# Two-slot scratch output for the masked row-max reductions in the attention score phase

A Trainium2 kernel in raw Bass, reviewed for correctness before it was run.

## The reference

~~~python
import numpy as np
import jax
import jax.numpy as jnp
def _softmax(x, axis=-1):
    return jax.nn.softmax(x, axis=axis)
def _gelu(x):
    return jax.nn.gelu(x, approximate=True)
def _silu(x):
    return jax.nn.silu(x)
def _sigmoid(x):
    return jax.nn.sigmoid(x)
def _layernorm(x, axis=-1, eps=1e-05):
    m = jnp.mean(x, axis=axis, keepdims=True)
    v = jnp.var(x, axis=axis, keepdims=True)
    return (x - m) / jnp.sqrt(v + eps)
def _scatter_add(tgt, idx, src, axis=0):
    return tgt.at[idx].add(src)
def _segment_sum(src, seg, n):
    return jax.ops.segment_sum(src, seg, n)
kernel_name = 'mk_macaron_d1_jaxref_r8_ef791e'
def setup_inputs(seed: int=0):
    np.random.seed(seed)
    _w = jnp.asarray
    def _L0_attn_setup():
        import jax, jax.numpy as jnp
        import numpy as np
        B, S, D = (4, 256, 128)
        H = 16
        HS = D // H
        SCALE = HS ** 0.5
        key = jax.random.key(seed)
        ks = jax.random.split(key, 9)
        std = 1.0 / np.sqrt(D)
        def lin(kw, kb, fan_in, fan_out):
            w = jax.random.uniform(kw, (fan_in, fan_out), minval=-std, maxval=std, dtype=jnp.float32)
            b = jax.random.uniform(kb, (fan_out,), minval=-std, maxval=std, dtype=jnp.float32)
            return (w, b)
        Wq, bq = lin(ks[0], ks[1], D, D)
        Wk, bk = lin(ks[2], ks[3], D, D)
        Wv, bv = lin(ks[4], ks[5], D, D)
        Wm, bm = lin(ks[6], ks[7], D, D)
        x = jax.random.normal(ks[8], (B, S, D), dtype=jnp.float32)
        return {'x': x, 'Wq': Wq, 'bq': bq, 'Wk': Wk, 'bk': bk, 'Wv': Wv, 'bv': bv, 'Wm': Wm, 'bm': bm}
    _L0_attn_in = _L0_attn_setup()
    def _L0_ffn_setup():
        import jax, jax.numpy as jnp
        import numpy as np
        DIM = 128
        MOE_HID = 64
        SHARED_HID = 256
        N_EXPERTS = 16
        TOP_K = 2
        NORM_TOPK_PROB = True
        key = jax.random.key(seed)
        ks = jax.random.split(key, 9)
        s = 0.02
        x = jax.random.normal(ks[0], (2, 128, DIM), dtype=jnp.float32)
        Wg = jax.random.normal(ks[1], (N_EXPERTS, DIM), dtype=jnp.float32) * s
        We_gate = jax.random.normal(ks[2], (N_EXPERTS, MOE_HID, DIM), dtype=jnp.float32) * s
        We_up = jax.random.normal(ks[3], (N_EXPERTS, MOE_HID, DIM), dtype=jnp.float32) * s
        We_down = jax.random.normal(ks[4], (N_EXPERTS, DIM, MOE_HID), dtype=jnp.float32) * s
        Ws_gate = jax.random.normal(ks[5], (SHARED_HID, DIM), dtype=jnp.float32) * s
        Ws_up = jax.random.normal(ks[6], (SHARED_HID, DIM), dtype=jnp.float32) * s
        Ws_down = jax.random.normal(ks[7], (DIM, SHARED_HID), dtype=jnp.float32) * s
        Wsg = jax.random.normal(ks[8], (1, DIM), dtype=jnp.float32) * s
        return {'x': x, 'Wg': Wg, 'We_gate': We_gate, 'We_up': We_up, 'We_down': We_down, 'Ws_gate': Ws_gate, 'Ws_up': Ws_up, 'Ws_down': Ws_down, 'Wsg': Wsg}
    _L0_ffn_in = _L0_ffn_setup()
    _d = {'L0_attn_x': _L0_attn_in['x'], 'L0_attn_Wq': _L0_attn_in['Wq'], 'L0_attn_bq': _L0_attn_in['bq'], 'L0_attn_Wk': _L0_attn_in['Wk'], 'L0_attn_bk': _L0_attn_in['bk'], 'L0_attn_Wv': _L0_attn_in['Wv'], 'L0_attn_bv': _L0_attn_in['bv'], 'L0_attn_Wm': _L0_attn_in['Wm'], 'L0_attn_bm': _L0_attn_in['bm'], 'L0_ffn_Wg': _L0_ffn_in['Wg'], 'L0_ffn_We_gate': _L0_ffn_in['We_gate'], 'L0_ffn_We_up': _L0_ffn_in['We_up'], 'L0_ffn_We_down': _L0_ffn_in['We_down'], 'L0_ffn_Ws_gate': _L0_ffn_in['Ws_gate'], 'L0_ffn_Ws_up': _L0_ffn_in['Ws_up'], 'L0_ffn_Ws_down': _L0_ffn_in['Ws_down'], 'L0_ffn_Wsg': _L0_ffn_in['Wsg']}
    _x0 = _d['L0_attn_x']
    _d['L0_attn_x'] = jax.random.normal(jax.random.fold_in(jax.random.key(seed), 1), (2, 1024, 128), dtype=_x0.dtype)
    del _x0
    return _d
def reference(L0_attn_x, L0_attn_Wq, L0_attn_bq, L0_attn_Wk, L0_attn_bk, L0_attn_Wv, L0_attn_bv, L0_attn_Wm, L0_attn_bm, L0_ffn_Wg, L0_ffn_We_gate, L0_ffn_We_up, L0_ffn_We_down, L0_ffn_Ws_gate, L0_ffn_Ws_up, L0_ffn_Ws_down, L0_ffn_Wsg):
    def _L0_attn_ref(x, Wq, bq, Wk, bk, Wv, bv, Wm, bm):
        import jax, jax.numpy as jnp
        import numpy as np
        B, S, D = (4, 256, 128)
        H = 16
        HS = D // H
        SCALE = HS ** 0.5
        bs, seq, _ = x.shape
        def heads(w, b):
            return (x @ w + b).reshape(bs, seq, H, HS).transpose(0, 2, 1, 3)
        q = heads(Wq, bq)
        k = heads(Wk, bk)
        v = heads(Wv, bv)
        scores = jnp.einsum('bhqd,bhkd->bhqk', q, k) / SCALE
        causal_mask = jnp.arange(seq)[None, :] > jnp.arange(seq)[:, None]
        scores = jnp.where(causal_mask, jnp.float32(-1000000000000.0), scores)
        probs = jax.nn.softmax(scores, axis=-1)
        attn = jnp.einsum('bhqk,bhkd->bhqd', probs, v)
        attn = attn.transpose(0, 2, 1, 3).reshape(bs, seq, H * HS)
        return attn @ Wm + bm
    def _L0_ffn_ref(x, Wg, We_gate, We_up, We_down, Ws_gate, Ws_up, Ws_down, Wsg):
        import jax, jax.numpy as jnp
        import numpy as np
        DIM = 128
        MOE_HID = 64
        SHARED_HID = 256
        N_EXPERTS = 16
        TOP_K = 2
        NORM_TOPK_PROB = True
        B, S, D = x.shape
        xt = x.reshape(-1, D)
        gates = jax.nn.softmax(xt @ Wg.T, axis=-1)
        scores, inds = jax.lax.top_k(gates, TOP_K)
        if NORM_TOPK_PROB:
            scores = scores / jnp.sum(scores, axis=-1, keepdims=True)
        g = jnp.einsum('td,ehd->teh', xt, We_gate)
        u = jnp.einsum('td,ehd->teh', xt, We_up)
        h = jax.nn.silu(g) * u
        y_all = jnp.einsum('teh,edh->ted', h, We_down)
        y_sel = jnp.take_along_axis(y_all, inds[:, :, None], axis=1)
        y = jnp.sum(y_sel * scores[:, :, None], axis=1)
        shared = jax.nn.silu(xt @ Ws_gate.T) * (xt @ Ws_up.T) @ Ws_down.T
        y = y + jax.nn.sigmoid(xt @ Wsg.T) * shared
        return y.reshape(B, S, D)
    x = L0_attn_x
    x = x + 0.5 * _L0_ffn_ref(_layernorm(x, axis=-1), L0_ffn_Wg, L0_ffn_We_gate, L0_ffn_We_up, L0_ffn_We_down, L0_ffn_Ws_gate, L0_ffn_Ws_up, L0_ffn_Ws_down, L0_ffn_Wsg)
    x = x + _L0_attn_ref(_layernorm(x, axis=-1), L0_attn_Wq, L0_attn_bq, L0_attn_Wk, L0_attn_bk, L0_attn_Wv, L0_attn_bv, L0_attn_Wm, L0_attn_bm)
    x = x + 0.5 * _L0_ffn_ref(_layernorm(x, axis=-1), L0_ffn_Wg, L0_ffn_We_gate, L0_ffn_We_up, L0_ffn_We_down, L0_ffn_Ws_gate, L0_ffn_Ws_up, L0_ffn_Ws_down, L0_ffn_Wsg)
    return x
_drawn_inputs = setup_inputs
def setup_inputs(seed=0):
    import zlib
    import numpy as np
    out = dict(_drawn_inputs(seed))
    spreads = {}
    factors = {'L0_attn_Wq': 4.286,
     'L0_attn_bq': 8.0,
     'L0_attn_Wk': 4.276,
     'L0_attn_bk': 8.0,
     'L0_ffn_Wg': 8.0,
     'L0_ffn_We_gate': 8.0,
     'L0_ffn_We_up': 8.0,
     'L0_ffn_We_down': 8.0,
     'L0_ffn_Ws_gate': 8.0,
     'L0_ffn_Ws_up': 8.0,
     'L0_ffn_Ws_down': 8.0,
     'L0_ffn_Wsg': 8.0}
    for name, (base, spread) in spreads.items():
        noise = np.random.default_rng([zlib.crc32(name.encode()), seed]).standard_normal(out[name].shape)
        drawn = base * np.exp(spread * noise) if base else spread * noise
        out[name] = jnp.asarray(drawn.astype(out[name].dtype))
    for name, factor in factors.items():
        out[name] = (out[name] * factor).astype(out[name].dtype)
    return out
~~~

## The kernel before

This version failed with a data race:

~~~text
RaceCondition: Single-core race (core 0)
WRITE(junk) without proper synchronization with prior op WRITE(junk) which is DVE instruction #265, but this WRITE is only synchronized with DVE instructions through #264.
Prior Instruction I-5083 : DVE TENSOR_TENSOR_REDUCE_ADD_MAX wait:S[a_psum]>=1 out=[dt.bfloat16@junk_set:[[512, 128], [1, 128]], dt.float32@mmx_set:[[64, 128], [1, 1]]] in=[dt.float32@ps_set+2048:[[4096, 128], [1, 128]], dt.float32@mask_set+384:[[512, 128], [1, 128]], -300000000000000000000000000000000000000, 1] isa_opcode=174 verify=True op_name=TENSOR_TENSOR_REDUCE_ADD_MAX rd1_en=True subdim=0 shape=CustomDveShape.TTSS imm2=0.0 row=1 perf_max=0 stateful=False 
Current Instruction I-5085 : DVE TENSOR_TENSOR_REDUCE_ADD_MAX wait:S[a_psum]>=2 out=[dt.bfloat16@junk_set:[[512, 128], [1, 128]], dt.float32@mmx_set+4:[[64, 128], [1, 1]]] in=[dt.float32@ps_set+2560:[[4096, 128], [1, 128]], dt.float32@mask_set+384:[[512, 128], [1, 128]], -300000000000000000000000000000000000000, 1] isa_opcode=174 verify=True op_name=TENSOR_TENSOR_REDUCE_ADD_MAX rd1_en=True subdim=0 shape=CustomDveShape.TTSS imm2=0.0 row=1 perf_max=0 stateful=False 
~~~

~~~python
import concourse.bass as bass
from concourse import mybir
from contextlib import ExitStack
F32 = mybir.dt.float32
BF16 = mybir.dt.bfloat16
U32 = mybir.dt.uint32
ALU = mybir.AluOpType
ACT = mybir.ActivationFunctionType
AX = mybir.AxisListType
P = 128
D = 128
B, S = 2, 1024
T = B * S
NT = T // P
CH = 512
TC = CH // P
NCH = T // CH
E, MH, SH = 16, 64, 256
EH = E * MH + SH
NF = EH // P
NR = E + 1
H, HS = 16, 8
SCALE = HS ** -0.5
NQ = 4
HQ = H // NQ
TB = S // P
CB = S // CH
ROWS = 9 * HS
SHIFT = ROWS
VC = 32
EPS = 1e-5
BIG = -1e30
HALF0 = [(0, h, i, 0) for i in range(TC) for h in range(HQ)]
HALF1 = [(1, h, i, p) for i in range(TC) for h in range(HQ) for p in range(2)]
TURNS = HALF0 + HALF1[:2] + ["max0"] + HALF1[2:] + ["max1"]
NTURN = len(TURNS)
LAST_MAX0 = 16
LAST_MAX1 = NTURN - 1
UNITS = [(cc, j) for cc in range(CB) for j in range(TC * (cc + 1))]
NU = len(UNITS)
NPB = 3
def unit_shape(cc, j):
    q0 = max(CH * cc, P * j)
    return q0, CH * (cc + 1) - q0, P * j >= CH * cc
def macaron(nc, x_in, w_gate, w_up, w_down, w_route, Wq, bq, Wk, bk, Wv, bv, Wm, bm, out):
    ctx = ExitStack()
    with ctx:
        def sb(name, shape, dt=F32):
            return ctx.enter_context(nc.sbuf_tensor(name, shape, dt))
        def sem(name):
            return ctx.enter_context(nc.semaphore(name))
        x = sb("x", [P, NT, D])
        wg = sb("wg", [P, NF, P])
        wu = sb("wu", [P, NF, P])
        wd = sb("wd", [P, NF, D])
        wr = sb("wr", [P, NR])
        wq = sb("wq", [P, P])
        wk = sb("wk", [P, P])
        wv = sb("wv", [P, P])
        wm = sb("wm", [P, P])
        bqk = sb("bqk", [P, 2])
        bqs = sb("bqs", [P, 1])
        bvb = sb("bvb", [P, P])
        bmr = sb("bmr", [1, P])
        ones_row = sb("ones_row", [1, P])
        ident = sb("ident", [P, P])
        identb = sb("identb", [P, P], BF16)
        sel = sb("sel", [3 * NR, NF, P], BF16)
        iota_e = sb("iota_e", [P, E])
        neg_half = sb("neg_half", [P, TC])
        mask = sb("mask", [P, CH])
        st = sb("st", [P, TC, 6])
        mv = sb("mv", [P, TC, 2])
        ve = sb("ve", [P, TC])
        rstd = sb("rstd", [P, TC])
        xn = sb("xn", [P, TC, D])
        xT = sb("xT", [P, NCH, CH])
        xTa = xT[:, 0:CB, :]
        lgT = sb("lgT", [NR, CH])
        lg = sb("lg", [P, TC, NR])
        mx8 = sb("mx8", [P, TC, 8])
        ix8 = sb("ix8", [P, TC, 8], U32)
        ixf = sb("ixf", [P, TC, 2])
        dz = sb("dz", [P, 2, TC])
        th = sb("th", [P, 2, TC])
        rw = sb("rw", [P, 3, TC])
        e1 = sb("e1", [P, TC, E])
        e2 = sb("e2", [P, TC, E])
        cf = sb("cf", [P, TC, NR])
        cr = sb("cr", [P, TC, NR])
        cp = sb("cp", [P, TC, 3, NR], BF16)
        cT = sb("cT", [3 * NR, NCH, CH], BF16)
        sg = sb("sg", [P, 2, CH])
        su = sb("su", [P, 2, CH])
        hh = sb("hh", [P, 2, CH])
        yT = sb("yT", [P, CH])
        qf = sb("qf", [P, 2, CH])
        qr = sb("qr", [P, 2, CH])
        qp = sb("qp", [P, 2, 3, CH], BF16)
        Qs = sb("Qs", [P, NQ, HQ, S], BF16)
        Ks = sb("Ks", [P, NQ, HQ, S], BF16)
        zrow = sb("zrow", [2, S], BF16)
        Vs = sb("Vs", [P, TB, H, VC])
        junk = sb("junk", [P, CH], BF16)
        mmx = sb("mmx", [P, 2, 2, HQ, TC])
        m2 = sb("m2", [P, 2, HQ, TC, 2])
        srow = sb("srow", [HQ * TC, 2, 2, P], BF16)
        pr = sb("pr", [P, NPB, HQ, CH])
        oT = sb("oT", [P, NQ, S])
        rec = sb("rec", [P, 2, H])
        at = sb("at", [P, 2, P])
        atT = sb("atT", [P, 2, P])
        ps = ctx.enter_context(nc.psum_tensor("ps", [P, 8, CH], F32))
        parts = nc.dram_tensor("parts", [2, 3, P, T], BF16, kind="Internal").ap()
        out_v = out.rearrange("(n p) d -> p n d", p=P)
        x_loaded = [sem(f"x_loaded{c}") for c in range(NCH)]
        ffn_w_loaded = sem("ffn_w_loaded")
        attn_w_loaded = sem("attn_w_loaded")
        const_step = sem("const_step")
        const_done = sem("const_done")
        pads_done = sem("pads_done")
        vstep = sem("vstep")
        out_stored = sem("out_stored")
        FFN_SEMS = ("ve_ready", "pow_done", "xn_ready", "xT_psum", "xT_ready", "lgT_psum", "lgT_ready",
                    "lg_psum", "lg_read", "dz_ready", "th_ready", "cp_ready", "cT_psum", "cT_ready",
                    "g_psum", "uc_psum", "sg_ready", "su_done", "h_ready", "h_used",
                    "yT_ready", "yb_psum", "y_added")
        ffn_sems = [{n: sem(f"{n}{k}") for n in FFN_SEMS} for k in range(2)]
        bqs_ready = sem("bqs_ready")
        aq_ve, aq_pow, aq_xn = sem("aq_ve"), sem("aq_pow"), sem("aq_xn")
        aq_xT_psum, aq_xT = sem("aq_xT_psum"), sem("aq_xT")
        qk_psum, v_psum = sem("qk_psum"), sem("v_psum")
        part0_ready, rest_ready = sem("part0_ready"), sem("rest_ready")
        part1_ready, part2_ready = sem("part1_ready"), sem("part2_ready")
        v_ready = sem("v_ready")
        parts_stored = sem("parts_stored")
        stack_loaded = [sem(f"stack_loaded{n}") for n in range(NQ)]
        shift_loaded = [sem(f"shift_loaded{h}") for h in range(2)]
        a_psum, a_done, max1_ready = sem("a_psum"), sem("a_done"), sem("max1_ready")
        st_psum, exp_done, p_masked, pv_done = sem("st_psum"), sem("exp_done"), sem("p_masked"), sem("pv_done")
        o_ready = sem("o_ready")
        ot_psum, at_done, atT_psum, atT_ready = sem("ot_psum"), sem("at_done"), sem("atT_psum"), sem("atT_ready")
        mo_psum, xa_added = sem("mo_psum"), sem("xa_added")
        blk = ctx.enter_context(nc.Block())
        def ge(eng, s, v):
            if not isinstance(v, int) or v > 0:
                eng.wait_ge(s, v)
        def tiles(c):
            return bass.ds(c * TC, TC)
        @blk.sync
        def _(sp):
            x_v = x_in.rearrange("(n p) d -> p n d", p=P)
            sp.dma_start(x[:, 0:TC, :], x_v[:, 0:TC, :]).then_inc(x_loaded[0], 16)
            sp.dma_start(wr[:], w_route).then_inc(ffn_w_loaded, 16)
            sp.dma_start(wg[:], w_gate.rearrange("d (f p) -> d f p", p=P)).then_inc(ffn_w_loaded, 16)
            sp.dma_start(wu[:], w_up.rearrange("d (f p) -> d f p", p=P)).then_inc(ffn_w_loaded, 16)
            sp.dma_start(wd[:], w_down.rearrange("(f p) d -> p f d", p=P)).then_inc(ffn_w_loaded, 16)
            for c in range(1, NCH):
                sp.dma_start(x[:, c * TC:(c + 1) * TC, :], x_v[:, c * TC:(c + 1) * TC, :]).then_inc(x_loaded[c], 16)
            for w, src in ((wq, Wq), (wk, Wk), (wv, Wv), (wm, Wm)):
                sp.dma_start(w[:], src).then_inc(attn_w_loaded, 16)
            sp.dma_start(bqk[:, 0:1], bq.rearrange("(p a) -> p a", a=1)).then_inc(attn_w_loaded, 16)
            sp.dma_start(bqk[:, 1:2], bk.rearrange("(p a) -> p a", a=1)).then_inc(attn_w_loaded, 16)
            sp.dma_start(bvb[:], bv.rearrange("(a p) -> a p", a=1).broadcast_to([P, P])).then_inc(attn_w_loaded, 16)
            sp.dma_start(bmr[:], bm.rearrange("(a p) -> a p", a=1)).then_inc(attn_w_loaded, 16)
            sp.wait_ge(pads_done, 1)
            def batch(b):
                for cc in range(CB):
                    sp.wait_ge(part2_ready, b * CB + cc + 1)
                    for s in range(2):
                        sp.dma_start(parts[s, :, :, bass.ds(b * S + cc * CH, CH)].rearrange("a p t -> p a t"),
                                     qp[:, s, :, :]).then_inc(parts_stored, 16)
                sp.wait_ge(parts_stored, (b + 1) * CB * 32)
                for n in range(NQ):
                    rows = slice(n * HQ * HS, (n + 1) * HQ * HS)
                    for a in range(3):
                        for a2 in range(3):
                            r0 = (a * 3 + a2) * HS
                            for s, part, dst in ((0, a, Qs), (1, a2, Ks)):
                                sp.dma_start(dst[r0:r0 + HS, n, :, :],
                                             parts[s, part, rows, bass.ds(b * S, S)]
                                             .rearrange("(h d) t -> d h t", d=HS)).then_inc(stack_loaded[n], 16)
                    sp.dma_start(Qs[SHIFT:SHIFT + 2, n, :, :], zrow[:].unsqueeze(1).broadcast_to([2, HQ, S])).then_inc(stack_loaded[n], 16)
                for n in range(NQ):
                    for half in range(2):
                        turn = TURNS.index(f"max{half}")
                        sp.wait_ge(a_done, (b * NQ + n) * NTURN + turn + 1)
                        for part in range(2):
                            for h in range(HQ):
                                sp.dma_start(Qs[SHIFT + part:SHIFT + part + 1, n, h, half * CH:(half + 1) * CH],
                                             srow[h * TC:(h + 1) * TC, half, part, :]).then_inc(shift_loaded[half], 16)
            loop(sp, 0, B, batch)
            for c in range(NCH):
                sp.wait_ge(ffn_sems[1]["y_added"], c + 1)
                sp.dma_start(out_v[:, c * TC:(c + 1) * TC, :], x[:, c * TC:(c + 1) * TC, :]).then_inc(out_stored, 16)
            sp.wait_ge(out_stored, NCH * 16)
        @blk.gpsimd
        def _(pool):
            done = [0]
            def step(ins):
                done[0] += 1
                ins.then_inc(const_step, 1)
                pool.wait_ge(const_step, done[0])
            pool.memset(ones_row[:], 1.0)
            pool.memset(neg_half[:], -0.5)
            pool.memset(ident[:], 0.0)
            pool.memset(mask[:], 0.0)
            step(pool.memset(sel[:], 0.0))
            pool.affine_select(out=ident[:], in_=ident[:], compare_op=ALU.not_equal, fill=1.0, base=0,
                               pattern=[[-1, P]], channel_multiplier=1)
            last = mask[:, CH - P:CH]
            pool.affine_select(out=last, in_=last, compare_op=ALU.is_ge, fill=BIG, base=0,
                               pattern=[[-1, P]], channel_multiplier=1)
            routed = sel[:, 0:E * MH // P, :].rearrange("r f (s m) -> r f s m", m=MH)
            shared = sel[:, E * MH // P:NF, :]
            for part in range(3):
                pool.affine_select(out=routed, in_=routed, compare_op=ALU.not_equal, fill=1.0, base=-NR * part,
                                   pattern=[[-P // MH, E * MH // P], [-1, P // MH], [0, MH]], channel_multiplier=1)
                step(pool.affine_select(out=shared, in_=shared, compare_op=ALU.not_equal, fill=1.0,
                                        base=-NR * part - E, pattern=[[0, SH // P], [0, P]], channel_multiplier=1))
            step(pool.iota(iota_e[:], pattern=[[1, E]], base=0, channel_multiplier=0, allow_small_or_imprecise_dtypes=True))
            pool.tensor_copy(identb[:], ident[:]).then_inc(const_done, 1)
            def inv_sqrt(ready, done, n):
                pool.wait_ge(ready, n)
                pool.tensor_tensor(rstd[:], ve[:], neg_half[:], ALU.pow).then_inc(done, 1)
            for c in range(NCH):
                inv_sqrt(ffn_sems[0]["ve_ready"], ffn_sems[0]["pow_done"], c + 1)
            pool.wait_ge(ffn_sems[0]["pow_done"], NCH)
            step(pool.memset(Qs[64:P, :, :, :], 0.0))
            step(pool.memset(Ks[64:P, :, :, :], 1.0))
            pool.memset(zrow[:], 0.0)
            step(pool.memset(Vs[:], 0.0))
            pool.memset(Vs[:, :, :, HS:HS + 1], 1.0).then_inc(pads_done, 1)
            def batch(b):
                for cc in range(CB):
                    inv_sqrt(aq_ve, aq_pow, b * CB + cc + 1)
                diag = 0
                for n in range(NQ):
                    for u, (cc, j) in enumerate(UNITS):
                        if unit_shape(cc, j)[2]:
                            U = n * NU + u
                            diag += 1
                            pool.wait_ge(exp_done, (b * NQ * NU + U + 1) * 2)
                            v = pr[:, U % NPB, :, 0:P]
                            pool.affine_select(out=v, in_=v, compare_op=ALU.is_ge, fill=0.0, base=0,
                                               pattern=[[0, HQ], [1, P]], channel_multiplier=-1).then_inc(p_masked, 1)
            loop(pool, 0, B, batch)
            for c in range(NCH):
                inv_sqrt(ffn_sems[1]["ve_ready"], ffn_sems[1]["pow_done"], c + 1)
        @blk.scalar
        def _(act):
            def ffn(s):
                def body(c, first, last):
                    for f in range(NF):
                        g = c * NF + f
                        act.wait_ge(s["g_psum"], g + 1)
                        ge(act, s["su_done"], g - 1)
                        act.activation(sg[:, f % 2, :], ps[:, f % 2, :], ACT.Silu).then_inc(s["sg_ready"], 1)
                        if f == 2 and not first:
                            evac_y(c - 1)
                        if f == 3 and not last:
                            evac_xT(c + 1)
                        if f == 4 and not last:
                            evac_lgT(c + 1)
                        if f == 7 and not last:
                            tanh(c + 1)
                    if not last:
                        evac_cT(c + 1)
                def evac_xT(c):
                    act.wait_ge(s["xT_psum"], c + 1)
                    act.activation(xT[:, c, :], ps[:, 7, :], ACT.Copy).then_inc(s["xT_ready"], 1)
                def evac_lgT(c):
                    act.wait_ge(s["lgT_psum"], c + 1)
                    act.activation(lgT[:], ps[0:NR, 7, :], ACT.Copy).then_inc(s["lgT_ready"], 1)
                def tanh(c):
                    act.wait_ge(s["dz_ready"], c + 1)
                    act.activation(th[:], dz[:], ACT.Tanh, scale=0.5).then_inc(s["th_ready"], 1)
                def evac_cT(c):
                    act.wait_ge(s["cT_psum"], c + 1)
                    act.activation(cT[:, c, :],
                                   ps[0:3 * NR, 7, 0:CH // 2].bitcast(BF16), ACT.Copy).then_inc(s["cT_ready"], 1)
                def evac_y(c):
                    act.wait_ge(s["h_used"], (c + 1) * NF)
                    ge(act, s["yb_psum"], c)
                    act.activation(yT[:], ps[:, 6, :], ACT.Copy).then_inc(s["yT_ready"], 1)
                evac_xT(0)
                evac_lgT(0)
                tanh(0)
                evac_cT(0)
                body(0, True, False)
                loop(act, 1, NCH - 1, lambda c: body(c, False, False))
                body(NCH - 1, False, True)
                evac_y(NCH - 1)
            def batch(b):
                for cc in range(CB):
                    n = b * CB + cc
                    act.wait_ge(aq_xT_psum, n + 1)
                    act.activation(xTa[:, cc, :], ps[:, 4 * cc, :], ACT.Copy).then_inc(aq_xT, 1)
                    act.wait_ge(qk_psum, n + 1)
                    ge(act, part2_ready, n)
                    ge(act, parts_stored, n * 32)
                    for s, (bias, scale) in enumerate(((bqs[:, 0:1], SCALE), (bqk[:, 1:2], 1.0))):
                        act.activation(qf[:, s, :], ps[:, 4 * cc + 1 + s, :], ACT.Identity, bias=bias, scale=scale)
                        ins = act.activation(qp[:, s, 0, :], ps[:, 4 * cc + 1 + s, :], ACT.Identity, bias=bias, scale=scale)
                    ins.then_inc(part0_ready, 1)
                    act.wait_ge(rest_ready, n + 1)
                    act.activation(qp[:, :, 1, :], qr[:], ACT.Copy).then_inc(part1_ready, 1)
                for U in range(NQ * NU):
                    n, (cc, j) = U // NU, UNITS[U % NU]
                    w = unit_shape(cc, j)[1]
                    for hp in range(2):
                        k = (b * NQ * NU + U) * 2 + hp
                        act.wait_ge(st_psum, k + 1)
                        if hp == 0:
                            ge(act, pv_done, b * NQ * NU + U - NPB + 1 if U >= NPB else b * NQ * NU)
                        act.activation(pr[:, U % NPB, 2 * hp:2 * hp + 2, 0:w], ps[:, 2 * hp:2 * hp + 2, 0:w],
                                       ACT.Exp).then_inc(exp_done, 1)
                    if U % NU == 4 or (U % NU == 0 and U > 0):
                        evac_o(b, n * 2 - (1 if U % NU == 0 else 0))
                evac_o(b, 2 * NQ - 1)
                for i in range(TB):
                    m = b * TB + i
                    act.wait_ge(atT_psum, m + 1)
                    ge(act, mo_psum, m - 1 if i else b * TB)
                    act.activation(atT[:, i % 2, :], ps[:, 2 + i % 2, 0:P], ACT.Copy).then_inc(atT_ready, 1)
            def evac_o(b, k):
                n, cc = k // 2, k % 2
                act.wait_ge(pv_done, (b * NQ + n) * NU + (TC if cc == 0 else NU))
                act.activation(oT[:, n, cc * CH:(cc + 1) * CH], ps[:, 6 + cc, :], ACT.Copy).then_inc(o_ready, 1)
            act.wait_ge(attn_w_loaded, 8 * 16)
            act.mul(bqs[:], bqk[:, 0:1], SCALE).then_inc(bqs_ready, 1)
            ffn(ffn_sems[0])
            act.wait_ge(bqs_ready, 1)
            loop(act, 0, B, batch)
            ffn(ffn_sems[1])
        @blk.tensor
        def _(pe):
            def ffn(s):
                def turn_x(c):
                    pe.wait_ge(s["xn_ready"], c + 1)
                    for t in range(TC):
                        mm_ = pe.transpose(ps[:, 7, t * P:(t + 1) * P], xn[:, t, :], ident[:])
                    mm_.then_inc(s["xT_psum"], 1)
                def logits(c):
                    pe.wait_ge(s["xT_ready"], c + 1)
                    pe.matmul(ps[0:NR, 7, :], wr[:], xT[:, c, :], start=True, stop=True).then_inc(s["lgT_psum"], 1)
                def turn_logits(c):
                    pe.wait_ge(s["lgT_ready"], c + 1)
                    for t in range(TC):
                        mm_ = pe.transpose(ps[:, 7, t * NR:(t + 1) * NR], lgT[:, t * P:(t + 1) * P], ident[0:NR, 0:NR])
                    mm_.then_inc(s["lg_psum"], 1)
                def turn_weights(c):
                    pe.wait_ge(s["cp_ready"], c + 1)
                    for t in range(TC):
                        mm_ = pe.transpose(ps[0:3 * NR, 7, 0:CH // 2].bitcast(BF16)[:, t * P:(t + 1) * P],
                                           cp[:, t, :, :].rearrange("p a r -> p (a r)"), identb[:])
                    mm_.then_inc(s["cT_psum"], 1)
                def up(c, f):
                    g = c * NF + f
                    ge(pe, s["sg_ready"], g - 1)
                    pe.matmul(ps[:, f % 2, :], wg[:, f, :], xT[:, c, :], start=True, stop=True).then_inc(s["g_psum"], 1)
                    ge(pe, s["su_done"], g - 1)
                    pe.matmul(ps[:, 2 + f % 2, :], wu[:, f, :], xT[:, c, :], start=True, stop=True)
                    ge(pe, s["h_ready"], g - 1)
                    pe.matmul(ps[:, 4 + f % 2, :], sel[:, f, :], cT[:, c, :], start=True, stop=True)\
                        .then_inc(s["uc_psum"], 1)
                def down(c, f):
                    pe.wait_ge(s["h_ready"], c * NF + f + 1)
                    if f == 0:
                        ge(pe, s["yT_ready"], c)
                    pe.matmul(ps[:, 6, :], wd[:, f, :], hh[:, f % 2, :], start=f == 0, stop=f == NF - 1)\
                        .then_inc(s["h_used"], 1)
                def turn_y(c):
                    pe.wait_ge(s["yT_ready"], c + 1)
                    for t in range(TC):
                        mm_ = pe.transpose(ps[:, 7, t * P:(t + 1) * P], yT[:, t * P:(t + 1) * P], ident[:])
                    mm_.then_inc(s["yb_psum"], 1)
                def body(c, first, last):
                    if last or True:
                        pe.wait_ge(s["cT_ready"], c + 1)
                    for f in range(NF):
                        up(c, f)
                        if f < 2:
                            if not first:
                                down(c - 1, NF - 2 + f)
                        else:
                            down(c, f - 2)
                        if f == 2 and not last:
                            turn_x(c + 1)
                        if f == 3 and not last:
                            logits(c + 1)
                        if f == 4 and not last:
                            turn_logits(c + 1)
                        if f == 5 and not first:
                            if not last:
                                pe.wait_ge(s["lg_read"], c + 2)
                            turn_y(c - 1)
                        if f == 9 and not last:
                            if not first:
                                pe.wait_ge(s["y_added"], c)
                            turn_weights(c + 1)
                turn_x(0)
                logits(0)
                turn_logits(0)
                turn_weights(0)
                body(0, True, False)
                loop(pe, 1, NCH - 1, lambda c: body(c, False, False))
                body(NCH - 1, False, True)
                down(NCH - 1, NF - 2)
                down(NCH - 1, NF - 1)
                pe.wait_ge(s["y_added"], NCH - 1)
                turn_y(NCH - 1)
                pe.wait_ge(s["y_added"], NCH)
            def project(b):
                for cc in range(CB):
                    n = b * CB + cc
                    pe.wait_ge(aq_xn, n + 1)
                    for t in range(TC):
                        mm_ = pe.transpose(ps[:, 4 * cc, t * P:(t + 1) * P], xn[:, t, :], ident[:])
                    mm_.then_inc(aq_xT_psum, 1)
                    pe.wait_ge(aq_xT, n + 1)
                    pe.matmul(ps[:, 4 * cc + 1, :], wq[:], xTa[:, cc, :], start=True, stop=True)
                    pe.matmul(ps[:, 4 * cc + 2, :], wk[:], xTa[:, cc, :], start=True, stop=True).then_inc(qk_psum, 1)
                    for t in range(TC):
                        mm_ = pe.matmul(ps[:, 4 * cc + 3, t * P:(t + 1) * P], xTa[:, cc, t * P:(t + 1) * P], wv[:],
                                        start=True, stop=True)
                    mm_.then_inc(v_psum, 1)
            def a_turn(b, n, k):
                a = (b * NQ + n) * NTURN + k
                ge(pe, a_done, a - 1 if n or k > 1 else b * NQ * NTURN)
                bank = 4 + k % 2
                turn = TURNS[k]
                if turn == "max0" or turn == "max1":
                    if turn == "max0":
                        pe.wait_ge(a_done, (b * NQ + n) * NTURN + LAST_MAX0)
                    else:
                        pe.wait_ge(max1_ready, b * NQ + n + 1)
                    pe.transpose(ps[0:HQ * TC, bank, 0:P],
                                 mmx[:, n % 2, int(turn[3]), :, :].rearrange("p h i -> p (h i)"), ident[:]).then_inc(a_psum, 1)
                    return
                half, h, i, piece = turn
                q = half * CH + i * P
                w = CH if half > piece else (i + 1) * P
                pe.matmul(ps[:, bank, 0:w], Qs[:, n, h, q:q + P], Ks[:, n, h, piece * CH:piece * CH + w],
                          start=True, stop=True).then_inc(a_psum, 1)
            def st_pair(b, U, hp):
                n, (cc, j) = U // NU, UNITS[U % NU]
                k = (b * NQ * NU + U) * 2 + hp
                ge(pe, exp_done, k - 1 if U else b * NQ * NU * 2)
                if hp == 0 and (j == 0):
                    pe.wait_ge(shift_loaded[cc], (b * NQ + n + 1) * 2 * HQ * 16)
                q0, w, _ = unit_shape(cc, j)
                for x_ in range(2):
                    h = 2 * hp + x_
                    mm_ = pe.matmul(ps[:, h, 0:w], Ks[:, n, h, j * P:(j + 1) * P], Qs[:, n, h, q0:q0 + w],
                                    start=True, stop=True)
                mm_.then_inc(st_psum, 1)
            def pv(b, U):
                n, (cc, j) = U // NU, UNITS[U % NU]
                q0, w, diag = unit_shape(cc, j)
                pe.wait_ge(exp_done, (b * NQ * NU + U + 1) * 2)
                if diag:
                    pe.wait_ge(p_masked, (b * NQ + n) * TB + j + 1)
                if j == 0:
                    ge(pe, o_ready, b * 2 * NQ + max(0, 2 * n + cc - 1))
                for h in range(HQ):
                    mm_ = pe.matmul(ps[VC * h:VC * (h + 1), 6 + cc, CH - w:CH], Vs[:, j, n * HQ + h, :],
                                    pr[:, U % NPB, h, 0:w], start=j == 0, stop=j == TC * (cc + 1) - 1,
                                    tile_position=(0, VC * h))
                mm_.then_inc(pv_done, 1)
            def batch(b):
                project(b)
                pe.wait_ge(part2_ready, (b + 1) * CB)
                pe.wait_ge(v_ready, (b + 1) * CB)
                pe.wait_ge(stack_loaded[0], (b + 1) * 19 * 16)
                for k in range(NTURN - 1):
                    a_turn(b, 0, k)
                for U in range(NQ * NU):
                    n, u = U // NU, U % NU
                    more = n + 1 < NQ
                    if u == 0 and more:
                        pe.wait_ge(stack_loaded[n + 1], (b + 1) * 19 * 16)
                    st_pair(b, U, 0)
                    if u == 0:
                        a_turn(b, n, NTURN - 1)
                    if more:
                        for k in range(4 * u, 4 * u + 2):
                            a_turn(b, n + 1, k)
                    st_pair(b, U, 1)
                    if more:
                        for k in range(4 * u + 2, 4 * u + 4):
                            a_turn(b, n + 1, k)
                        if u == NU - 1:
                            a_turn(b, n + 1, NTURN - 2)
                    if U:
                        pv(b, U - 1)
                pv(b, NQ * NU - 1)
                pe.wait_ge(o_ready, (b + 1) * 2 * NQ)
                for i in range(TB + 2):
                    if i < TB:
                        ge(pe, at_done, b * TB + max(0, i - 1))
                        for n in range(NQ):
                            mm_ = pe.transpose(ps[:, i % 2, n * P:(n + 1) * P], oT[:, n, i * P:(i + 1) * P], ident[:])
                        mm_.then_inc(ot_psum, 1)
                    if 0 <= i - 1 < TB:
                        k = i - 1
                        pe.wait_ge(at_done, b * TB + k + 1)
                        ge(pe, atT_ready, b * TB + max(0, k - 1))
                        pe.transpose(ps[:, 2 + k % 2, 0:P], at[:, k % 2, :], ident[:]).then_inc(atT_psum, 1)
                    if i >= 2:
                        k = i - 2
                        pe.wait_ge(atT_ready, b * TB + k + 1)
                        ge(pe, xa_added, b * TB + max(0, k - 1))
                        pe.matmul(ps[:, 4 + k % 2, 0:P], atT[:, k % 2, :], wm[:], start=True, stop=False)
                        pe.matmul(ps[:, 4 + k % 2, 0:P], ones_row[:], bmr[:], start=False, stop=True).then_inc(mo_psum, 1)
                pe.wait_ge(xa_added, (b + 1) * TB)
            pe.wait_ge(const_done, 1)
            pe.wait_ge(ffn_w_loaded, 4 * 16)
            ffn(ffn_sems[0])
            pe.wait_ge(attn_w_loaded, 8 * 16)
            pe.wait_ge(pads_done, 1)
            loop(pe, 0, B, batch)
            ffn(ffn_sems[1])
        @blk.vector
        def _(dve):
            class Steps:
                base, n = 0, 0
            def step(ins):
                Steps.n += 1
                ins.then_inc(vstep, 1)
                dve.wait_ge(vstep, Steps.base + Steps.n)
            def counted_loop(start, end, body, per_turn):
                base = Steps.base + Steps.n
                def turn(i):
                    Steps.base, Steps.n = base + (i - start) * per_turn, 0
                    body(i)
                    assert Steps.n == per_turn, (Steps.n, per_turn)
                loop(dve, start, end, turn)
                Steps.base, Steps.n = base + (end - start) * per_turn, 0
            def layernorm(c, n, ready, done, xn_ready):
                for t in range(TC):
                    ins = dve.bn_stats(st[:, t, :], x[:, bass.ds(c * TC + t, 1), :].rearrange("p a d -> p (a d)"))
                step(ins)
                for t in range(TC):
                    ins = dve.bn_aggr(mv[:, t, :], st[:, t, :])
                step(ins)
                dve.tensor_scalar(ve[:], mv[:, :, 1], EPS, None, ALU.add).then_inc(ready, 1)
                dve.wait_ge(done, n + 1)
                for t in range(TC):
                    ins = dve.tensor_scalar(xn[:, t, :], x[:, bass.ds(c * TC + t, 1), :].rearrange("p a d -> p (a d)"),
                                            mv[:, t, 0:1], rstd[:, t:t + 1], ALU.subtract, ALU.mult)
                ins.then_inc(xn_ready, 1)
            def ffn(s, load):
                def norm(c):
                    if load:
                        dve.wait_ge(x_loaded[c] if isinstance(c, int) else x_rest, 16)
                    ge(dve, s["xT_psum"], c)
                    layernorm(c, c, s["ve_ready"], s["pow_done"], s["xn_ready"])
                def route(c):
                    dve.wait_ge(s["lg_psum"], c + 1)
                    dve.tensor_copy(lg[:], ps[:, 7, 0:TC * NR].rearrange("p (t r) -> p t r", r=NR)).then_inc(s["lg_read"], 1)
                    dve.wait_ge(s["lg_read"], c + 1)
                    for t in range(TC):
                        ins = dve.max(mx8[:, t, :], lg[:, t, 0:E])
                    step(ins)
                    for t in range(TC):
                        ins = dve.max_index(ix8[:, t, :], mx8[:, t, :], lg[:, t, 0:E])
                    step(ins)
                    dve.tensor_tensor(dz[:, 0, :], mx8[:, :, 1], mx8[:, :, 0], ALU.subtract)
                    dve.tensor_copy(dz[:, 1, :], lg[:, :, E]).then_inc(s["dz_ready"], 1)
                    step(dve.tensor_copy(ixf[:], ix8[:, :, 0:2]))
                    experts = iota_e[:].unsqueeze(1).broadcast_to([P, TC, E])
                    dve.tensor_tensor(e1[:], experts, ixf[:, :, 0:1].broadcast_to([P, TC, E]), ALU.is_equal)
                    step(dve.tensor_tensor(e2[:], experts, ixf[:, :, 1:2].broadcast_to([P, TC, E]), ALU.is_equal))
                def weigh(c):
                    dve.wait_ge(s["th_ready"], c + 1)
                    step(dve.tensor_scalar(rw[:, 0:2, :], th[:], 1.0, 0.25, ALU.add, ALU.mult))
                    dve.tensor_copy(cf[:, :, E], rw[:, 1, :])
                    step(dve.tensor_scalar(rw[:, 2, :], rw[:, 0, :], -1.0, 0.5, ALU.mult, ALU.add))
                    dve.tensor_tensor(e1[:], e1[:], rw[:, 2, :].unsqueeze(2).broadcast_to([P, TC, E]), ALU.mult)
                    step(dve.tensor_tensor(e2[:], e2[:], rw[:, 0, :].unsqueeze(2).broadcast_to([P, TC, E]), ALU.mult))
                    step(dve.tensor_tensor(cf[:, :, 0:E], e1[:], e2[:], ALU.add))
                    ge(dve, s["cT_psum"], c)
                    step(dve.tensor_copy(cp[:, :, 0, :], cf[:]))
                    step(dve.tensor_tensor(cr[:], cf[:], cp[:, :, 0, :], ALU.subtract))
                    step(dve.tensor_copy(cp[:, :, 1, :], cr[:]))
                    dve.tensor_tensor(cp[:, :, 2, :], cr[:], cp[:, :, 1, :], ALU.subtract).then_inc(s["cp_ready"], 1)
                def times_u(c, f):
                    g = c * NF + f
                    dve.wait_ge(s["sg_ready"], g + 1)
                    dve.wait_ge(s["uc_psum"], g + 1)
                    dve.tensor_tensor(su[:, f % 2, :], ps[:, 2 + f % 2, :], sg[:, f % 2, :], ALU.mult).then_inc(s["su_done"], 1)
                def times_c(c, f):
                    g = c * NF + f
                    dve.wait_ge(s["su_done"], g + 1)
                    ge(dve, s["h_used"], g - 1)
                    dve.tensor_tensor(hh[:, f % 2, :], ps[:, 4 + f % 2, :], su[:, f % 2, :], ALU.mult).then_inc(s["h_ready"], 1)
                def add_y(c):
                    dve.wait_ge(s["yb_psum"], c + 1)
                    xs = x[:, bass.ds(c * TC, TC), :]
                    dve.tensor_tensor(xs, ps[:, 7, :].rearrange("p (t d) -> p t d", d=D), xs, ALU.add).then_inc(s["y_added"], 1)
                def body(c, first, last):
                    for f in range(NF):
                        times_u(c, f)
                        if f:
                            times_c(c, f - 1)
                        elif not first:
                            times_c(c - 1, NF - 1)
                        if f == 1 and not last:
                            norm(c + 1)
                        if f == 5 and not last:
                            route(c + 1)
                        if f == 6 and not first:
                            add_y(c - 1)
                        if f == 8 and not last:
                            weigh(c + 1)
                norm(0)
                route(0)
                weigh(0)
                body(0, True, False)
                counted_loop(1, NCH - 1, lambda c: body(c, False, False), 13)
                body(NCH - 1, False, True)
                times_c(NCH - 1, NF - 1)
                add_y(NCH - 1)
            def a_turn(b, n, k):
                dve.wait_ge(a_psum, (b * NQ + n) * NTURN + k + 1)
                bank, turn = 4 + k % 2, TURNS[k]
                if turn == "max0" or turn == "max1":
                    half = int(turn[3])
                    ge(dve, shift_loaded[half], (b * NQ + n) * 2 * HQ * 16)
                    step(dve.tensor_scalar(srow[:, half, 0, :], ps[0:HQ * TC, bank, 0:P], -1.0, None, ALU.mult))
                    dve.scalar_tensor_tensor(out=srow[:, half, 1, :], in0=ps[0:HQ * TC, bank, 0:P], scalar=-1.0,
                                             in1=srow[:, half, 0, :], op0=ALU.mult, op1=ALU.subtract).then_inc(a_done, 1)
                    return
                half, h, i, piece = turn
                dst = m2[:, n % 2, h, i, piece:piece + 1] if half else mmx[:, n % 2, 0, h, i:i + 1]
                if half > piece:
                    dve.reduce_max(dst, ps[:, bank, :], AX.X).then_inc(a_done, 1)
                else:
                    w = (i + 1) * P
                    dve.tensor_tensor_reduce(out=junk[:, 0:w], in0=ps[:, bank, 0:w], in1=mask[:, CH - w:CH], scale=1.0,
                                             scalar=-3e38, op0=ALU.add, op1=ALU.max, accum_out=dst).then_inc(a_done, 1)
                if k == NTURN - 2:
                    dve.wait_ge(a_done, (b * NQ + n) * NTURN + NTURN - 1)
                    dve.tensor_tensor(mmx[:, n % 2, 1, :, :], m2[:, n % 2, :, :, 0], m2[:, n % 2, :, :, 1],
                                      ALU.max).then_inc(max1_ready, 1)
            def batch(b):
                for cc in range(CB):
                    n = b * CB + cc
                    ge(dve, aq_xT_psum, n)
                    layernorm(b * CB + cc, n, aq_ve, aq_pow, aq_xn)
                    if cc:
                        split(b, 0)
                split(b, 1)
                for k in range(NTURN - 1):
                    a_turn(b, 0, k)
                for n in range(NQ):
                    a_turn(b, n, NTURN - 1)
                    if n + 1 < NQ:
                        for k in range(NTURN - 1):
                            a_turn(b, n + 1, k)
                for i in range(TB + 1):
                    if i < TB:
                        m = b * TB + i
                        dve.wait_ge(ot_psum, m + 1)
                        heads = ps[:, i % 2, :].rearrange("p (h v) -> p h v", v=VC)
                        step(dve.reciprocal(rec[:, i % 2, :], heads[:, :, HS]))
                        ge(dve, atT_psum, b * TB + max(0, i - 1))
                        dve.tensor_tensor(at[:, i % 2, :].rearrange("p (h d) -> p h d", d=HS), heads[:, :, 0:HS],
                                          rec[:, i % 2, :].unsqueeze(2).broadcast_to([P, H, HS]), ALU.mult).then_inc(at_done, 1)
                    if i:
                        k = i - 1
                        dve.wait_ge(mo_psum, b * TB + k + 1)
                        xs = x[:, bass.ds(b * TB + k, 1), :].rearrange("p a d -> p (a d)")
                        dve.tensor_tensor(xs, ps[:, 4 + k % 2, 0:P], xs, ALU.add).then_inc(xa_added, 1)
            def split(b, cc):
                n = b * CB + cc
                dve.wait_ge(part0_ready, n + 1)
                dve.tensor_tensor(qr[:], qf[:], qp[:, :, 0, :], ALU.subtract).then_inc(rest_ready, 1)
                dve.wait_ge(v_psum, n + 1)
                dve.tensor_tensor(Vs[:, cc * TC:(cc + 1) * TC, :, 0:HS],
                                  ps[:, 4 * cc + 3, :].rearrange("p (t h d) -> p t h d", h=H, d=HS),
                                  bvb[:].rearrange("p (h d) -> p h d", d=HS).unsqueeze(1).broadcast_to([P, TC, H, HS]),
                                  ALU.add).then_inc(v_ready, 1)
                dve.wait_ge(part1_ready, n + 1)
                dve.tensor_tensor(qp[:, :, 2, :], qr[:], qp[:, :, 1, :], ALU.subtract).then_inc(part2_ready, 1)
            dve.wait_ge(const_done, 1)
            ffn(ffn_sems[0], True)
            dve.wait_ge(ffn_sems[0]["y_added"], NCH)
            dve.wait_ge(attn_w_loaded, 8 * 16)
            dve.wait_ge(pads_done, 1)
            counted_loop(0, B, batch, 2 * CB + 2 * NQ + TB)
            dve.wait_ge(xa_added, NT)
            ffn(ffn_sems[1], False)
def loop(eng, start, end, body):
    for i in range(start, end):
        body(i)
_OUT = ("out_dram", (B, S, D))
def kernel(**inputs):
    import numpy as np
    import concourse.bacc as bacc
    from concourse.bass_utils import run_bass_kernel_spmd
    a = {k.removeprefix("L0_"): np.asarray(v) for k, v in inputs.items()}
    hid = lambda e, s: np.concatenate([e.reshape(E * MH, D), s], 0).T
    arrays = {
        "x": a["attn_x"].reshape(T, D),
        "w_gate": hid(a["ffn_We_gate"], a["ffn_Ws_gate"]),
        "w_up": hid(a["ffn_We_up"], a["ffn_Ws_up"]),
        "w_down": np.concatenate([a["ffn_We_down"].transpose(0, 2, 1).reshape(E * MH, D), a["ffn_Ws_down"].T], 0),
        "w_route": np.concatenate([a["ffn_Wg"], a["ffn_Wsg"]], 0).T,
    }
    for n in ("Wq", "bq", "Wk", "bk", "Wv", "bv", "Wm", "bm"):
        arrays[n] = a["attn_" + n]
    arrays = {f"in_{n}": np.ascontiguousarray(v) for n, v in arrays.items()}
    nc = bacc.Bacc("TRN2", target_bir_lowering=False, num_devices=1)
    args = [nc.dram_tensor(n, v.shape, mybir.dt.from_np(v.dtype), kind="ExternalInput").ap() for n, v in arrays.items()]
    args.append(nc.dram_tensor(_OUT[0], (T, D), F32, kind="ExternalOutput").ap())
    macaron(nc, *args)
    r = run_bass_kernel_spmd(nc, [arrays], core_ids=[0])
    return r.results[0][_OUT[0]].reshape(_OUT[1])
~~~

## The change

The row-max pass of attention runs `tensor_tensor_reduce` on the Vector engine. Its full-width result goes to the scratch tensor `junk`, and only `accum_out` is kept. The change gives `junk` two slots selected by `k % 2`, matching the two PSUM banks that the score turns alternate between. Consecutive turns then never write the same scratch bytes, and the existing bank handshake between the Tensor and Vector engines orders each reuse without a new wait.

~~~diff
--- before.py
+++ after.py
@@ -100,9 +100,9 @@
         Qs = sb("Qs", [P, NQ, HQ, S], BF16)
         Ks = sb("Ks", [P, NQ, HQ, S], BF16)
         zrow = sb("zrow", [2, S], BF16)
         Vs = sb("Vs", [P, TB, H, VC])
-        junk = sb("junk", [P, CH], BF16)
+        junk = sb("junk", [P, 2, CH], BF16)
         mmx = sb("mmx", [P, 2, 2, HQ, TC])
         m2 = sb("m2", [P, 2, HQ, TC, 2])
         srow = sb("srow", [HQ * TC, 2, 2, P], BF16)
         pr = sb("pr", [P, NPB, HQ, CH])
@@ -637,9 +637,9 @@
                 if half > piece:
                     dve.reduce_max(dst, ps[:, bank, :], AX.X).then_inc(a_done, 1)
                 else:
                     w = (i + 1) * P
-                    dve.tensor_tensor_reduce(out=junk[:, 0:w], in0=ps[:, bank, 0:w], in1=mask[:, CH - w:CH], scale=1.0,
+                    dve.tensor_tensor_reduce(out=junk[:, k % 2, 0:w], in0=ps[:, bank, 0:w], in1=mask[:, CH - w:CH], scale=1.0,
                                              scalar=-3e38, op0=ALU.add, op1=ALU.max, accum_out=dst).then_inc(a_done, 1)
                 if k == NTURN - 2:
                     dve.wait_ge(a_done, (b * NQ + n) * NTURN + NTURN - 1)
                     dve.tensor_tensor(mmx[:, n % 2, 1, :, :], m2[:, n % 2, :, :, 0], m2[:, n % 2, :, :, 1],
~~~

## The check

The check is the build for the chip, then a run in the instruction-level simulator with its race detector on. The run must end, and the outputs must be finite and agree with the reference within bounds. The ways it can end:

A. it passes
B. a data race: two accesses to the same memory (SBUF, PSUM or DRAM) that nothing orders, a PSUM bank conflict among them
C. a semaphore race: a wait that different increments can meet, or an increment or clear that is not ordered with a wait and can change what the wait sees
D. deadlock or hang: instructions wait on each other for ever, whether the build finds the cycle, the simulator stops, or the run times out
E. NaN or inf turns up in an output or on the way
F. wrong values: finite, but they differ from the reference by more than the check allows
G. a read of memory that was never written or still holds another tile's data, or an access out of bounds
H. the build refuses the kernel: no space, an operand or instruction that the hardware rules do not allow, or a check of the builder such as low-precision accumulation
I. the chip stops the program with an error

## The review, before the run

**Scratch reuse (the reported race).** Turn k now writes `junk[:, k % 2, 0:w]`, so turns k and k+1 are disjoint. Turns k and k+2 need an order.
- The Tensor engine's turn k+2 runs `ge(pe, a_done, a - 1 ...)` with a = base+k+2, so it waits for a_done ≥ base+k+1, which is turn k's own increment.
- It then increments `a_psum`, and the Vector engine waits `a_psum` ≥ base+k+3 before turn k+2. The order is transitive through the Tensor engine.
- The old error says the write was synchronized "through #264", just short of turn 0. That is consistent with the detector following order through other engines.

**Boundaries of that argument.** `NTURN` is 16+32+2 = 50, which is even, so parity carries across n.
- `max0` is turn 18 and `max1` is turn 49; neither touches `junk`.
- In half 1, `junk` is written at turn 17 (slot 1) and at 20, 22, …, 48 (slot 0).
- Turn 0 of the next n waits for a_done ≥ 50(n+1)−1, so turn 48 has finished. Turn 1 waits for all 50.
- At batch 1, turns 0 and 1 wait for `b * NQ * NTURN` = 200. Turn 2 waits for base+1.

**Max results.**
- `mmx` half 0 is read after `a_done` ≥ base+16.
- `m2` is read after the wait for base+49, and `max1_ready` gates the second transpose.
- Reuse at n+2 is ordered by the in-order `a_psum` turns.

**Shift rows.**
- `srow` is rewritten only after `shift_loaded[half]` reaches 128 per earlier n (8 DMAs × 16). Two rounds therefore never share the count in flight.
- The DMA into `Qs` rows 72–73 waits for turn 18 or 49. By then, the score reads of that half are over.
- The `zrow` reset in batch 1 follows `part2_ready`, which follows all batch 0 Tensor work.

**Probabilities and PV.**
- `pr` has three slots. ACT waits `pv_done` ≥ U−2, so unit U−3 is finished.
- There are 8 diagonal units per n, matching the wait `(b*NQ+n)*TB + j + 1`.
- Banks 6 and 7 are guarded by `o_ready` ≥ 2n+cc−1, and 8 evacuations occur per batch.
- Each head's accumulation sits in its own 32-partition quadrant, and its j == 0 matmul covers all 512 columns. The zero region described on the Trainium skill's PSUM page therefore fits.

**Score banks.** Banks 0–3 wait on `exp_done` ≥ k−1. Banks 4 and 5 follow the turn handshake.

**Output stage.** `rec`, `at`, `atT` and banks 0–5 alternate by parity, and each waits on the consumer two steps back. The batch ends on `xa_added`.

**Second FFN.** It uses fresh semaphores with the schedule the first FFN already ran. Leftover buffers are ordered by `xa_added` ≥ 16 and by the `vstep` waits.

**Progress.** Turns 0–47 of n+1 spread as 4 × 12 units, plus turn 48 in the last unit. `max1` follows at the next u == 0. The Sync engine's waits run 19, 50, 69, … in the order in which they are produced. No cycle was found. Vector steps per batch are 4+8+8 = 20, matching `2 * CB + 2 * NQ + TB`.

**Space.** Per-partition sizes sum to about 210,712 bytes with the extra 1 KiB. The Trainium skill's SBUF page gives about 208 KiB usable on trn2 (212,992 bytes). That leaves about 2.2 KB; 32-byte padding of the small tensors would take roughly 200 bytes.

**Numerics.**
- Three-way bf16 splits keep all nine products, and the split shift is the same for every key of a query.
- Masked diagonal entries are exponentiated before being zeroed. Estimated score gaps of 50–60 stay below the fp32 overflow near 88.
- The sum column includes the maximum, so the reciprocal is safe.

**Least trust.** The earlier failure stopped at the second score turn, so everything after it has not been exercised: shift DMAs, PV, output stage, batch 1 and second FFN. One specific doubt is the PV stop flag, whose last matmul covers only 128 of the 512 columns.

Chances: A 0.83, B 0.06, C 0.01, D 0.02, E 0.01, F 0.04, G 0.01, H 0.02, I 0.00.

Forecast: A

## The result

The version passed the check.

## Why

**The reported race.** The only difference between the failing and the passing run is the second slot of `junk`. The two instructions in the error read `ps_set+2048` and `ps_set+2560`, which are banks 4 and 5, and wait for `a_psum` values 1 and 2. They are turns 0 and 1 of the first batch and head group.

For those two turns the Tensor engine's line `ge(pe, a_done, a - 1 if n or k > 1 else b * NQ * NTURN)` gives 0, and `ge` skips a wait for 0. Nothing tied turn 1 to the end of turn 0, and both wrote the same bytes of `junk`. With `junk[:, k % 2, 0:w]` they write different slots.

**Reuse two turns later.** Turn k+2 writes turn k's slot.
- Its matmul waits for `a_done` of at least base+k+1, which includes turn k's own increment.
- The matmul then increments `a_psum`, and the Vector engine waits for that before it writes.

The order passes through the Tensor engine, and the detector accepted it. A looser wait, such as `a - 2` with a third PSUM bank, would have left turns k and k+2 unordered while `junk` still had two slots.

**Across head groups and batches.** `NTURN` is 50.
- Turn 48 is the last to write slot 0. Turn 0 of the next group waits for 49 finished turns, so turn 48 is among them.
- Slot 1 is last written at turn 17, far behind.
- Batch 1 starts from a wait for 200.

An odd `NTURN` would have put two neighbouring turns at a group boundary in the same bank, with a wait too weak by one.

**Row-max buffers.** The second half's maxima wait for `a_done` of base+49, then signal `max1_ready`. The transpose of turn 49 waits for that signal. Dropping the wait on the Vector side would have let `m2` be read right after the write by the same engine, with nothing in between.

**Shift rows.** `ge(dve, shift_loaded[half], (b * NQ + n) * 2 * HQ * 16)` holds back a rewrite of `srow` until all 8 DMAs of each earlier round have landed. The next round starts only after that wait. No partial count of two rounds can therefore meet it.

**Probabilities.** With three `pr` slots, unit U waits until unit U−3 has been consumed. Diagonal units also wait for `p_masked`, 8 per group.

**Accumulation.** Each head's output lies in its own 32-partition quadrant. The matmul with `start` at j = 0 covers all 512 columns, so the later, narrower ones add to columns already begun. The stop flag on the last 128-column matmul caused no failure.

**What the evidence does not settle.** The earlier run stopped at turn 1, so it says nothing of later code; the pass alone covers that. Score gaps, for this seed or for others, and the margin of the values against the bounds, are not shown. The altered waits and counts named above were not run.

## On a chip

No run on a chip is shown. The code orders every reuse of `junk`, `srow` and the score banks by semaphores rather than by expected timing, so those orders should carry over. The Trainium skill's ScalarE page measures an error of up to 165 ULP for `exp` on inputs in [1,2).

## The review in hindsight

The forecast was right. The deciding step was following turn k+2 through the Tensor engine: its wait for `a_done` of base+k+1 is turn k's own increment, and the Vector engine's `a_psum` wait passes that order on. Counting `NTURN` as 50 and placing the second half's `junk` writes at turn 17 and the even turns from 20 to 48 then closed the group boundary. It also read "through #264" in the old error properly, as a sign that the detector credits order through another engine.

One flaw is real. "Estimated score gaps of 50–60 stay below the fp32 overflow near 88" comes with no derivation, although masked entries do pass through `Exp` before they are zeroed. The pass shows that nothing failed for the inputs used, and it does not confirm the figure.

The doubt about the PV stop flag was named and left open, and the run showed no fault there.

## What to carry to other kernels

When slots are added in place of a wait, find the existing wait that covers the distance at which a slot comes round again, and check that its count includes the old writer's own increment. Then check the seam between groups: the number of turns, its parity, and the special value used for the first turns.
